# A change to a kernel

A Trainium2 kernel in Tile. Each change is traced through the code before it is run; then its result is given, and at the end why.

## The inputs

From the reference program:

~~~python
kernel_name = 'mk_gnn_resnorm_d1_gnn_128_55a191'
def setup_inputs(seed: int = 0):
    np.random.seed(seed)
    _w = jnp.asarray
    def _rec_inputs():
        import jax
        import jax.numpy as jnp
        _gk = jax.random.key(seed)
        x = -1.785e-05 + 0.08841 * jax.random.normal(jax.random.fold_in(_gk, 1), (50000, 128), jnp.float32)
        _s = jax.random.randint(jax.random.fold_in(_gk, 2), (400000,), 0, 50000, jnp.int32)
        _d = jax.random.randint(jax.random.fold_in(_gk, 3), (400000,), 0, 50000, jnp.int32)
        _loop = jnp.arange(50000, dtype=jnp.int32)
        src = jnp.concatenate([_s, _d, _loop])
        dst = jnp.concatenate([_d, _s, _loop])
        _o = jnp.argsort(dst, stable=True)
        src = src[_o]
        dst = dst[_o]
        edge_type_16 = jax.random.randint(jax.random.fold_in(_gk, 12), (850000,), 0, 16, jnp.int32)
        return x, src, dst, edge_type_16
    x, src, dst, edge_type_16 = _rec_inputs()
    def _L0_gnn_setup():
        import jax, jax.numpy as jnp
        import numpy as np
        N_ENT = 50000
        N_REL = 16
        N_BASES = 8
        H_DIM = 128
        N_EDGES = 800000
        def _rgcn_layer(h, src, dst, rel, basis, w_comp, loop_w, bias):
            W = jnp.einsum('rb,bio->rio', w_comp, basis)
            seg = dst.astype(jnp.int32) * N_REL + rel.astype(jnp.int32)
            agg = jax.ops.segment_sum(h[src], seg, num_segments=N_ENT * N_REL)
            agg = agg.reshape(N_ENT, N_REL, -1)
            msg = jnp.einsum('nri,rio->no', agg, W)
            out = msg + h @ loop_w + bias
            return jax.nn.relu(out)
        key = jax.random.key(seed)
        ks = jax.random.split(key, 12)
        s = 1.0 / np.sqrt(H_DIM)
        inp = {'entity_emb': jax.random.normal(ks[0], (N_ENT, H_DIM), jnp.float32) * s, 'basis1': jax.random.normal(ks[1], (N_BASES, H_DIM, H_DIM), jnp.float32) * s, 'w_comp1': jax.random.normal(ks[2], (N_REL, N_BASES), jnp.float32) * (1.0 / np.sqrt(N_BASES)), 'loop_w1': jax.random.normal(ks[3], (H_DIM, H_DIM), jnp.float32) * s, 'bias1': jnp.zeros((H_DIM,), jnp.float32), 'basis2': jax.random.normal(ks[4], (N_BASES, H_DIM, H_DIM), jnp.float32) * s, 'w_comp2': jax.random.normal(ks[5], (N_REL, N_BASES), jnp.float32) * (1.0 / np.sqrt(N_BASES)), 'loop_w2': jax.random.normal(ks[6], (H_DIM, H_DIM), jnp.float32) * s, 'bias2': jnp.zeros((H_DIM,), jnp.float32), 'src': jax.random.randint(ks[7], (N_EDGES,), 0, N_ENT, jnp.int32), 'dst': jax.random.randint(ks[8], (N_EDGES,), 0, N_ENT, jnp.int32), 'rel_type': jax.random.randint(ks[9], (N_EDGES,), 0, N_REL, jnp.int32)}
        return inp
    _L0_gnn_all = _L0_gnn_setup()
    _L0_gnn_in = {k: v for k, v in _L0_gnn_all.items() if k in ('basis1', 'w_comp1', 'loop_w1', 'bias1', 'basis2', 'w_comp2', 'loop_w2', 'bias2', )}
    del _L0_gnn_all
    return {
        "x": x,
        "src": src,
        "dst": dst,
        "edge_type_16": edge_type_16,
        "L0_gnn_basis1": _L0_gnn_in["basis1"],
        "L0_gnn_w_comp1": _L0_gnn_in["w_comp1"],
        "L0_gnn_loop_w1": _L0_gnn_in["loop_w1"],
        "L0_gnn_bias1": _L0_gnn_in["bias1"],
        "L0_gnn_basis2": _L0_gnn_in["basis2"],
        "L0_gnn_w_comp2": _L0_gnn_in["w_comp2"],
        "L0_gnn_loop_w2": _L0_gnn_in["loop_w2"],
        "L0_gnn_bias2": _L0_gnn_in["bias2"],
    }
~~~

## The kernel

This version passes the check below. Parts that the changes do not touch are left out, as marked.

~~~python
import heapq
from contextlib import ExitStack
import concourse.bass as bass
import concourse.tile as tile
from concourse import mybir
from concourse._compat import with_exitstack
from concourse.bass import ds
F32 = mybir.dt.float32
I32 = mybir.dt.int32
BF16 = mybir.dt.bfloat16
U8 = mybir.dt.uint8
U16 = mybir.dt.uint16
AF = mybir.ActivationFunctionType
OP = mybir.AluOpType
AX = mybir.AxisListType
PSUM = bass.MemoryType.PSUM
DRAM = bass.MemoryType.DRAM
P = 128
EPR = 850000
ROW = 10
WINDOWS = (30, 21)
WN = max(WINDOWS)
K = 10
RUN = 672
HALF = K // 2
LIVE = HALF * P
BITS = 6
LK = 64
LBITS = 10
FETCH = 2
AT = 8
PER = 5
Q = AT // 2
BANK = 512
WEIGHTS = AT * PER * 8
BITS_AT_ONCE = 168
# ... lines 37 to 40 left out
NEAR = 128
BATCH = 4
TURN = 3
PARTS = 3
BEHIND = 12
AFTER = 18
AT_ONCE = 4
SHARED = (range(6), (4, 5))
OWN = (range(6), range(4))
WIDE = 1
PARTS_OF = ((0, 3), (3, 5))
# ... lines 52 to 55 left out
def tile_rgcn_resnorm(
    ctx: ExitStack,
    tc: tile.TileContext,
    x: bass.AP,
    edges: bass.AP,
    row_last: bass.AP,
    basis1: bass.AP,
    w_comp1: bass.AP,
    loop_w1: bass.AP,
    bias1: bass.AP,
    basis2: bass.AP,
    w_comp2: bass.AP,
    loop_w2: bass.AP,
    bias2: bass.AP,
    out: bass.AP,
):
    nc = tc.nc
    N, D = x.shape
    NR, NB = w_comp1.shape
    E = edges.shape[1] // 3
    R, M = -(-E // RUN), E - N
    C = -(-M // (K * P))
    NG = -(-R // P)
# ... lines 79 to 85 stand in the diff
        return min(NG - 1, -(-(end + LIVE) * E // (M * RUN * P)) - 1) if j else 0
    assert D == P and N >= P and edges.shape[0] == 1 and AT * NR == P and len(PARTS_OF) == len(WINDOWS) and PARTS_OF[-1][1] == HALF and NB * sum(WINDOWS) <= BANK and WN + K * WN + BITS_AT_ONCE <= BANK and AT * PER * NB == WEIGHTS and PER == HALF and K == 2 * HALF and C >= 4 and M > 0 and N % C == 0 and N % J == 0 and GN == BANK and TURN == 3 and LOOPS <= P and C % BATCH == 1 and C > 4 * BATCH and RUN - LK // 2 == LIVE and 2 * C <= NG * P and N <= 1 << 16 and E % ROW == 0
    full, rest = divmod(N, P)
    U = divisor(full, 15)
    assert E < 1 << 24 and 2 * N < 1 << 24
    dram = ctx.enter_context(tc.tile_pool(name="dram", bufs=1, space=DRAM))
    H1 = dram.tile([N, D], F32, name="H1")
    H1T = dram.tile([P, N], F32, name="H1T")
    OFF = dram.tile([2 * C * len(WINDOWS), 1], I32, name="OFF")
    PM2 = dram.tile([-(-C // BATCH) * P, WEIGHTS], F32, name="PM2")
    CW = dram.tile([2 * NB, NGR * GN], F32, name="CW")
    FULL = dram.tile([2 * NP, 2], F32, name="FULL")
    REL = dram.tile([2 * C, LIVE], U8, name="REL")
    NL = -(-(N + LK) // GN) * GN
    LREL = dram.tile([2 * NL, 1], I32, name="LREL")
    consts = ctx.enter_context(tc.tile_pool(name="consts", bufs=1))
    col = consts.tile([P, P], F32, name="col")
    nc.gpsimd.iota(col, pattern=[[1, P]], base=0, channel_multiplier=0, allow_small_or_imprecise_dtypes=True)
    part = consts.tile([P, 1], F32, name="part")
    nc.gpsimd.iota(part, pattern=[[0, 1]], base=0, channel_multiplier=1, allow_small_or_imprecise_dtypes=True)
# ... lines 106 to 109 left out
    BASIS = consts.tile([P, NB, D], F32, name="basis")
    LOOP = consts.tile([P, D], F32, name="loop")
    BIAS_OF = []
    GIVEN = ((basis1, w_comp1, loop_w1, bias1), (basis2, w_comp2, loop_w2, bias2))
# ... lines 114 to 117 left out
    def matrices(n, engine):
        basis, _, loop_w, _ = GIVEN[n]
        engine.dma_start(BASIS, basis.rearrange("b i o -> i b o"))
        engine.dma_start(LOOP, loop_w)
    def weighed(brief):
# ... lines 123 to 140 left out
        for n, (basis, w_comp, loop_w, bias) in enumerate(GIVEN):
# ... lines 142 to 154 left out
            left, mine = ec, brief.tile([P, NB], F32, name="mine")
# ... lines 156 to 169 left out
    ps_a = ctx.enter_context(tc.tile_pool(name="ps_a", bufs=1, space=PSUM))
    ps_f = ctx.enter_context(tc.tile_pool(name="ps_f", bufs=1, space=PSUM))
    fixed = ps_f.tile([P, BANK], F32, name="fixed")
    ps_n = ctx.enter_context(tc.tile_pool(name="ps_n", bufs=1, space=PSUM))
    grid = fixed[:, :WN]
    nc.vector.tensor_copy(grid, col[:, :WN])
    class Turns:
        def __init__(self, tiles):
            self.tiles, self.held, self.turn = tiles, [None] * len(tiles), {}
        def take(self, read=None, among=None):
            among = tuple(among or range(len(self.tiles)))
            at = among[self.turn.get(among, 0) % len(among)]
            self.turn[among] = self.turn.get(among, 0) + 1
            if self.held[at] is not None:
                self.held[at]()
            self.held[at] = read
            return self.tiles[at]
    class Once:
        def __init__(self, what, *args):
            self.what, self.args = what, args
        def __call__(self):
            what, self.what = self.what, None
            if what is not None:
                what(*self.args)
    banks = Turns([ps_a.tile([P, BANK], F32, name=f"pa{i}") for i in range(6)])
    def gather(to, of, idx):
        return nc.gpsimd.indirect_dma_start(
            out=to, out_offset=None, in_=of, in_offset=bass.IndirectOffsetOnAxis(ap=idx, axis=0)
        )
    def turned(h, m, sb):
        tp = banks.take()
        nc.tensor.transpose(tp[:, :m], h, ident[:m, :m])
        hT = sb.tile([P, P], F32, name="hT")
        nc.scalar.copy(hT[:, :m], tp[:, :m])
        return hT[:, :m]
    def column(j, first, ap):
        return bass.AP(tensor=edges.tensor, offset=edges.offset + j * E + first, ap=ap)
    rows = [consts.tile([P, K, D], F32, name=f"g{i}") for i in range(GATHERS)]
# ... lines 208 to 214 stand in the diff
    odd = consts.tile([P, 1], F32, name="odd")
    picked = consts.tile([P, 5 * NG + 3 * len(ROWS)], F32, name="picked")
    ones = consts.tile([P, 1], F32, name="ones")
    place = consts.tile([P, RUN], F32, name="place")
    bit = fixed[:, WN + K * WN : WN + K * WN + BITS_AT_ONCE].bitcast(I32)
    odd_i = consts.tile([P, 1], I32, name="odd_i")
    nc.gpsimd.iota(odd_i, pattern=[[0, 1]], base=0, channel_multiplier=1)
    nc.vector.tensor_scalar(odd_i, odd_i, 1, None, op0=OP.bitwise_and)
    nc.vector.tensor_copy(odd, odd_i)
    nc.vector.tensor_scalar(apart_by, odd, float(NP), None, op0=OP.mult)
    nc.vector.memset(ones, 1.0)
    nc.gpsimd.iota(place, pattern=[[1, RUN]], base=0, channel_multiplier=0, allow_small_or_imprecise_dtypes=True)
    nc.vector.memset(squares, 0.0)
    nc.vector.memset(picked, 0.0)
    def set_up(pool):
        none = pool.tile([P, LIVE, 2], F32, name="parts").bitcast(I32).rearrange("p e w -> p (e w)")[:, : NL // P]
# ... lines 231 to 233 left out
        yield
    def read(j, to, first, step, length):
        whole = max(0, min(P, (E - length - first) // step + 1))
        at = j * E + first
        if whole:
            nc.sync.dma_start(
                to[:whole], bass.AP(tensor=edges.tensor, offset=edges.offset + at, ap=[[step, whole], [1, length]])
            )
        for row in range(whole, P):
            left = min(E - first - row * step, length)
            if left > 0:
                nc.sync.dma_start(
# ... lines 246 to 264 stand in the diff
        word = pool.tile([P, RUN], I32, name="word")
        d_i = pool.tile([P, RUN + 1], I32, name="d_i")
        r_i = pool.tile([P, RUN], I32, name="r_i")
        ends = r0 * RUN + P * RUN + 1 > E
        if ends:
            nc.vector.memset(word, 0)
            nc.vector.memset(d_i, N)
            nc.vector.memset(r_i, 0)
        read(1, d_i, r0 * RUN, RUN, RUN + 1)
        read(0, word, r0 * RUN, RUN, RUN)
        read(2, r_i, r0 * RUN, RUN, RUN)
        s_i = pool.tile([P, RUN], I32, name="s_i")
        if ends:
            nc.vector.memset(s_i, 0)
        read(0, s_i, r0 * RUN, RUN, RUN)
        if g:
            yield
        halves = word.bitcast(U16).rearrange("p (e h) -> p e h", h=2)
        quarters = word.bitcast(U8).rearrange("p (e q) -> p e q", q=4)
        first = pool.tile([P, 1], F32, name="run_first")
        nc.vector.tensor_copy(first, d_i[:, 0:1])
        k_f = pool.tile([P, RUN], F32, name="k_f")
        nc.vector.tensor_scalar(k_f, d_i[:, :RUN], first, None, op0=OP.subtract)
        filled = nc.scalar.copy(quarters[:, :, 3], r_i)
        loop = pool.tile([P, RUN], F32, name="loop_f")
        nc.vector.tensor_tensor(loop, d_i[:, 1:], d_i[:, :RUN], op=OP.subtract)
        nc.vector.scalar_tensor_tensor(quarters[:, :, 2], loop, 0.0, k_f, op0=OP.is_equal, op1=OP.mult)
        loops = pool.tile([P, 1], F32, name="loops")
        nc.vector.tensor_tensor(loops, d_i[:, RUN:], d_i[:, 0:1], op=OP.subtract)
        taken = pool.tile([P, 1], F32, name="taken")
        if ends:
            nc.vector.tensor_scalar(taken, part, float(m - 1), float(RUN), op0=OP.is_lt, op1=OP.mult)
            some = pool.tile([P, 1], F32, name="some")
            nc.vector.tensor_scalar(
                some, part, float(m - 1), float(min(RUN, E - (r0 + m - 1) * RUN)), op0=OP.is_equal, op1=OP.mult
            )
            nc.vector.tensor_add(taken, taken, some)
            nc.vector.tensor_tensor(taken, taken, loops, op=OP.subtract)
        else:
            nc.vector.tensor_scalar(taken, loops, -1.0, float(RUN), op0=OP.mult, op1=OP.add)
        to = pool.tile([P, 1], F32, name="to")
        nc.vector.scalar_tensor_tensor(to, part, float(RUN), first, op0=OP.mult, op1=OP.subtract)
        nc.vector.tensor_scalar(to, to, float(r0 * RUN), 0.0, op0=OP.add, op1=OP.max)
        to_i = pool.tile([P, 1], I32, name="to_i")
        nc.vector.scalar_tensor_tensor(to_i, to, float(NP - LIVE), apart_by, op0=OP.min, op1=OP.add)
        full = pool.tile([P, LIVE, 2], F32, name="full")
        nc.vector.memset(full, 0.0)
        for h in range(2):
            nc.sync.dma_start(
# ... lines 314 to 320 stand in the diff
        both = pool.tile([P, LIVE], F32, name="both")
        nc.vector.scalar_tensor_tensor(
            both, quarters[:, :LIVE, 3], float(1 << 16), quarters[:, :LIVE, 2], op0=OP.mult, op1=OP.add
        )
        nc.vector.scalar_tensor_tensor(full[:, :, 1], both, first, real, op0=OP.add, op1=OP.mult)
# ... lines 326 to 333 stand in the diff
        yield from loops_of(g, pool, m, d_i, k_f, r_i, loop, loops, asked)
        nc.vector.scalar_tensor_tensor(
            k_f, loop, 1.0, loop, op0=OP.mult, op1=OP.mult, accum_out=squares[:, g : g + 1]
        )
        yield
        itself = s_i.bitcast(F32)
        nc.vector.tensor_tensor(itself, s_i, d_i[:, :RUN], op=OP.is_equal)
        yield
        nc.vector.scalar_tensor_tensor(
            itself, loop, 1.0, itself, op0=OP.is_equal, op1=OP.mult, accum_out=picked[:, 5 * g : 5 * g + 1]
        )
        yield
        nc.vector.tensor_scalar(
            picked[:, 5 * g + 1 : 5 * g + 2], taken, float(LIVE), None, op0=OP.is_le
        )
        nc.vector.tensor_scalar(
            picked[:, 5 * g + 2 : 5 * g + 3], loops, float((1 << BITS) - 1), None, op0=OP.is_le
        )
        before = [ROWS[j + 1] for j in range(len(ROWS) - 1) if needed(j) < g]
        nc.vector.tensor_scalar(
            picked[0:1, 5 * g + 3 : 5 * g + 4],
            d_i[0:1, 0:1],
            float(r0 * RUN - max(before, default=0) * LIVE),
            None,
            op0=OP.is_le,
        )
        yield
    def loops_of(g, pool, m, d_i, k_f, r_i, loop, loops, asked):
        word = pool.tile([P, RUN], I32, name="word")
        halves = word.bitcast(U16).rearrange("p (e h) -> p e h", h=2)
        nc.scalar.activation(halves[:, :, 0], r_i, AF.Identity, bias=1.0)
        nc.vector.tensor_tensor(k_f, place, k_f, op=OP.subtract)
# ... lines 366 to 372 stand in the diff
        )
        to = pool.tile([P, 1], I32, name="l_to")
        nc.vector.scalar_tensor_tensor(to, odd, float(NL), d_i[:, 0:1], op0=OP.mult, op1=OP.add)
        yield
# ... lines 377 to 384 stand in the diff
    def rows_of(j, pool):
        r0 = ROWS[j]
        m = (ROWS[j + 1] if j + 1 < len(ROWS) else 2 * C) - r0
        parts = [pool.tile([P, LIVE, 2], F32, name=name) for name in ("full", "parts")]
        for h in range(2):
            nc.sync.dma_start(
                parts[h][:m],
                FULL[h * NP + r0 * LIVE : h * NP + (r0 + m) * LIVE].rearrange("(p e) w -> p e w", e=LIVE),
            )
        if j:
            yield
        srcf = pool.tile([P, LIVE], F32, name="both")
        nc.vector.tensor_tensor(srcf[:m], parts[0][:m, :, 0], parts[1][:m, :, 0], op=OP.add)
        node = pool.tile([P, RUN], I32, name="word")[:, :LIVE]
        nc.vector.tensor_tensor(node[:m], parts[0][:m, :, 1], parts[1][:m, :, 1], op=OP.add)
        halves = node.bitcast(U16).rearrange("p (e h) -> p e h", h=2)
        yield
        def put(of, to):
            by_row = to[:, r0 * HALF : (r0 + m) * HALF].rearrange("e (r k) -> e k r", k=HALF)
            by_chunk = to[:, r0 * HALF : (r0 + m) * HALF].rearrange("e (c k) -> e c k", k=K)
            for k0 in range(0, HALF, BANK // P):
                n = min(BANK // P, HALF - k0)
                tp = banks.take()
# ... lines 408 to 415 left out
                for k in range(n):
                    j0, j1 = next((j0, j1) for j0, j1 in PARTS_OF if k0 + k < j1)
                    at = 2 * j0 + k0 + k - j0
# ... lines 419 to 424 left out
        begin = pool.tile([P, len(WINDOWS)], F32, name="begin")
# ... lines 426 to 447 left out
        if (r0 + m) * LIVE > M:
            last = pool.tile([P, 1], F32, name="last")
# ... lines 450 to 452 left out
            beyond = pool.tile([P, LIVE, 2], F32, name="parts").rearrange("p e w -> p (e w)")[:, :LIVE]
# ... lines 454 to 469 left out
        nc.gpsimd.iota(
            away[:, :cs],
            pattern=[[N // C, cs]],
            base=r0 // 2 * (N // C),
# ... lines 474 to 478 left out
        for i, (most, op) in enumerate(((-NEAR, OP.is_ge), (NEAR, OP.is_le))):
            at = 5 * NG + len(ROWS) * (1 + i) + j
# ... lines 481 to 512 left out
    def normed(t, k, m, to, sb):
# ... lines 514 to 520 left out
        yield
# ... lines 522 to 524 left out
        nc.vector.scalar_tensor_tensor(nm[:m], mv[:m, :, 0], -1.0, rs[:m], op0=OP.mult, op1=OP.mult)
        yield
        for j in range(k):
            nc.scalar.activation(to[:, j, :], t[:, j, :], AF.Identity, bias=nm[:m, j : j + 1], scale=rs[:m, j : j + 1])
    def chunked():
        with (
            tc.tile_pool(name="pr", bufs=1) as pr,
            tc.tile_pool(name="hp", bufs=2) as hp,
            tc.tile_pool(name="sb", bufs=1) as sb,
        ):
            def ks(c):
                return min(K, -(-M // P) - c * K)
            def nodes(g):
# ... lines 538 to 543 stand in the diff
                return of[g * GN : g * GN + nodes(g) * J, :].rearrange("(p j) d -> p j d", j=J)
            class Weights:
                def __init__(self, c, n):
                    self.c, self.n = c, n
                    self.m = min(AT, 2 * (C - c)) * NR
                    self.keep = Once(self.kept)
                def load(self):
                    c, m = self.c, self.m
                    self.offs = hp.tile([1, BATCH * EACH], I32, name="offs")
                    some = min(BATCH, C - c) * EACH
                    nc.sync.dma_start(
                        self.offs[:, :some], OFF[c * EACH : c * EACH + some].rearrange("(p k) o -> p (k o)", p=1)
# ... lines 556 to 560 left out
                    self.rel = hp.tile([P, LIVE], U8, name="rel", bufs=1)
                    nc.sync.dma_start(
                        self.rel[:m],
                        bass.AP(
                            tensor=REL.tensor,
                            offset=REL.offset + 2 * c * LIVE,
# ... lines 567 to 569 left out
                def compare(self):
# ... lines 571 to 586 left out
                def kept(self):
                    for n in range(2):
                        pm = hp.tile([P, WEIGHTS], F32, name="pm") if n == 0 else hp.tile([P, WEIGHTS], F32, name="pm2", bufs=1)
                        for po, (j0, j1) in zip(self.po, PARTS_OF):
                            size = AT * (j1 - j0) * NB
                            nc.scalar.copy(
                                pm[:, AT * j0 * NB : AT * j1 * NB], po[:, n * size : (n + 1) * size]
                            )
                        if n == 0:
                            self.pm = pm
                        else:
                            c = self.c // BATCH
                            nc.sync.dma_start(PM2[c * P : (c + 1) * P, :], pm)
            class Group:
                def __init__(self, g, of, n, copied):
                    self.g, self.of, self.n, self.copied = g, of, n, copied
# ... lines 603 to 612 stand in the diff
                        nc.sync.dma_start(self.hT[:, :cnt], H1T[:, g * GN : g * GN + cnt])
                        return
                    end = min(N, (g + 1) * GN)
                    while stored[0] < min(NG, -(-(end + NEAR) * E // (N * RUN * P))):
                        next(coming)
                    loaded[0] = end
                    self.rel = hp.tile([P, GN], I32, name="lrel", bufs=1)
                    nc.sync.dma_start(
                        self.rel[:LOOPS, :cnt],
                        bass.AP(
                            tensor=LREL.tensor, offset=LREL.offset + g * GN, ap=[[NL, 2], [0, PARTS * NR], [1, cnt]]
                        ),
# ... lines 625 to 627 left out
                def turn(self):
                    m = self.m
                    self.po = banks.take(self.keep, SHARED[self.n])
                    for j in range(J):
                        nc.tensor.transpose(self.po[:, j * P : j * P + m], self.h[:m, j, :], ident[:m, :m])
                def turned(self):
                    nc.scalar.copy(
                        self.hT[:, : self.cnt].rearrange("d (p j) -> d j p", j=J),
                        self.po.rearrange("p (j e) -> p j e", j=J)[:, :, : self.m],
                    )
                def compare(self):
                    cnt = self.cnt
# ... lines 640 to 643 left out
                def combine(self):
                    self.comb = banks.take(self.combined)
                    nc.tensor.matmul(
                        self.comb[: 2 * NB, : self.cnt],
                        split[:LOOPS].rearrange("r n b -> r (n b)"),
                        self.is_rel[:LOOPS, : self.cnt],
# ... lines 650 to 652 left out
                def stored_comb(self):
                    cnt, at = self.cnt, self.g * GN
                    comb = hp.tile([P, GN], I32, name="lrel", bufs=1).bitcast(F32)[: 2 * NB]
                    nc.scalar.copy(comb[:, :cnt], self.comb[: 2 * NB, :cnt])
                    nc.sync.dma_start(CW[:, at : at + cnt], comb[:, :cnt])
                def widen(self, b):
                    self.wide[b] = sb.tile([P, AT_ONCE, GN], F32, name="wide", bufs=WIDE)
                    nc.sync.dma_start(
                        self.wide[b][:, :, : self.cnt],
                        bass.AP(
                            tensor=CW.tensor,
                            offset=CW.offset + (self.n * NB + b) * NGR * GN + self.g * GN,
                            ap=[[0, P], [NGR * GN, AT_ONCE], [1, self.cnt]],
                        ),
                    )
                def lay(self, b):
                    self.laid[b] = banks.take(self.owns[b], SHARED[self.n])
                    nc.scalar.copy(self.laid[b][:, : self.cnt], self.hT[:, : self.cnt])
# ... lines 671 to 704 stand in the diff
                    nc.scalar.activation(self.oT[:, :cnt], self.pn[:, :cnt], AF.Relu, bias=BIAS_OF[n])
                    if n == 0:
                        nc.sync.dma_start(H1T[:, g * GN : g * GN + cnt], self.oT[:, :cnt])
                    else:
                        self.xw = sb.tile([P, J, D], F32, name="rows")
                        nc.sync.dma_start(self.xw[: self.m], of_group(x, g))
                def back(self):
                    m = self.m
                    self.po = banks.take(self.kept, SHARED[self.n])
                    by_place = self.oT[:, : self.cnt].rearrange("o (p j) -> o j p", j=J)
                    for j in range(J):
                        nc.tensor.transpose(self.po[:m, j * D : (j + 1) * D], by_place[:, j, :], ident)
                def store(self, step):
                    g, m = self.g, self.m
                    if step == 0:
                        rows_back = self.po[:m].rearrange("p (j d) -> p j d", j=J)
                        self.t = sb.tile([P, J, D], F32, name="t")[:m]
                        if self.n == 0:
                            nc.scalar.copy(self.t, rows_back)
                            nc.sync.dma_start(of_group(H1, g), self.t)
                        else:
                            nc.vector.tensor_tensor(self.t, rows_back, self.xw[:m], op=OP.add)
                            self.norm = normed(self.t, J, m, self.t, sb)
                            next(self.norm)
                    elif self.n and step == 1:
                        next(self.norm)
                    elif self.n and step == 2:
                        done(self.norm)
                        nc.sync.dma_start(of_group(out, g), self.t)
                def planned(self, queue, free):
                    def later(when, *what):
                        queue(max(when, BEHIND) if self.g else when, *what)
                    from_chunk = -(-(self.g * GN - NEAR) // (N // C)) - 1
# ... lines 738 to 745 stand in the diff
                        later(went - 48, self.combine)
# ... lines 747 to 777 stand in the diff
            next(first_rows)
            next(first_rows)
            index = {}
            def indexed(n, b, copy):
                first_of, end_of = b * AHEAD * K, min(C, (b + 1) * AHEAD) * K
                index[n, b] = hp.tile([P, AHEAD * K], I32, name="index", bufs=3)
                return copy(index[n, b][:, : end_of - first_of], src[:, first_of:end_of])
            placed = indexed(0, 0, nc.vector.tensor_copy)
            beginning = ExitStack()
            beginning.enter_context(tc.issue_after(placed.ins))
            with tc.issue_after(filled.ins):
                weighed(pr)
            done(rest_of_set_up)
            done(first_rows)
            ready = [0]
            def later_rows():
                g = 0
                for j in range(1, len(ROWS)):
                    while g < needed(j):
                        g += 1
                        yield from runs(g, pr, lambda: loaded[0])
                        stored[0] = g + 1
                    yield from rows_of(j, pr)
# ... lines 801 to 808 left out
            for n, of in enumerate((x, H1)):
                def hot_of(c):
                    pm = batches[c // BATCH].pm
                    own = fixed[:, WN : WN + K * WN].rearrange("e (k w) -> e k w", w=WN)
                    nc.vector.tensor_tensor(
                        own,
                        grid[:, None, :].to_broadcast([P, K, WN]),
                        key[:, c * K : (c + 1) * K, None].to_broadcast([P, K, WN]),
                        op=OP.is_equal,
                    )
                    hot, at = hp.tile([P, 2 * NB * sum((j1 - j0) * w for (j0, j1), w in zip(PARTS_OF, WINDOWS))], F32, name="hot", bufs=3), 0
                    parts = []
                    for (j0, j1), w in zip(PARTS_OF, WINDOWS):
                        some = 2 * (j1 - j0)
                        part = hot[:, at : at + some * NB * w].rearrange("e (t b w) -> e t b w", b=NB, w=w)
                        at += some * NB * w
                        first_pm = (AT * j0 + c % BATCH * some) * NB
                        nc.vector.tensor_tensor(
                            part,
                            pm[:, first_pm : first_pm + some * NB].rearrange("e (t b) -> e t b", b=NB)[:, :, :, None].to_broadcast([P, some, NB, w]),
                            own[:, 2 * j0 : 2 * j1, None, WN - w :].to_broadcast([P, some, NB, w]),
                            op=OP.mult,
                        )
                        parts.append(part)
                    hots[c] = parts
                def add(c, half, i, pa):
                    which = (c % BATCH * 2 + half) * len(WINDOWS) + i
                    if (n, c // BATCH) != loaded_for[0]:
                        loaded_for[0] = n, c // BATCH
                        some = min(BATCH, C - c) * EACH
# ... lines 839 to 845 stand in the diff
                        into,
                        pa[:, before : before + NB * w].rearrange("d (b w) -> d b w", w=w),
                        into,
                        op=OP.add,
                    )
                hots, behind, copied, events = {}, [], [0], []
                def added_up_to(i):
                    while behind and behind[0][0] <= i + BEHIND:
                        add(*behind.pop(0)[1])
                def later(time, what, *args):
                    heapq.heappush(events, (time, len(order), what, args))
                    order.append(None)
                order = []
                def go_on(now):
                    while events and events[0][0] <= now:
                        _, _, what, args = heapq.heappop(events)
                        what(*args)
                batches = [Weights(c, n) for c in range(0, C, BATCH)]
                batches[0].load()
                if n == 0:
                    batches[0].compare()
# ... lines 867 to 871 left out
                for batch in batches[1:]:
                    when = K * (batch.c - 3) + PER + 3
                    later(when - 44, batch.load)
                    if n == 0:
                        later(when - 34, batch.compare)
                        later(when - AFTER, batch.multiply)
                        later(when, batch.keep)
                groups = [Group(g, of, n, copied) for g in range(NGR)]
                free = 0
                for one in groups:
                    free = one.planned(later, free)
                if n:
                    later(30, matrices, 1, nc.sync)
                for c in range(C):
                    if (c + FETCH + 3) % AHEAD == 0 and c + FETCH + 3 < C:
                        indexed(n, (c + FETCH + 3) // AHEAD, nc.scalar.copy)
                    if n == 0 and c == C - AHEAD // 2:
                        indexed(1, 0, nc.scalar.copy)
                    if n == 0 and c:
                        next(coming, None)
                        while ready[0] + 1 < len(ROWS) and 2 * min(C, c + FETCH + AHEAD + 4) > ROWS[ready[0] + 1]:
                            next(coming)
                    for to in range(0 if c == 0 else c + FETCH, min(C, c + FETCH + 1)):
                        buffer = (n * C + to) % GATHERS
                        for k in range(ks(to)):
                            gather(rows[buffer][:, k, :], of, index[n, to // AHEAD][:, to % AHEAD * K + k : to % AHEAD * K + k + 1])
                    g = rows[(n * C + c) % GATHERS]
# ... lines 899 to 906 stand in the diff
                        pa = banks.take(Once(added_up_to, last), OWN[n])
                        tiles = [(i, j) for i, (j0, j1) in enumerate(PARTS_OF) for j in range(j0, j1)]
                        tiles = [(i, j) for i, j in tiles if half * PER + j < ks(c)]
                        if c + 1 < C:
                            tiles.reverse()
                        mine = [[t for t in tiles if t[0] == i] for i in range(len(PARTS_OF))]
                        for at in range(PER):
                            if at < len(tiles):
                                i, j = tiles[at]
                                j0, j1 = PARTS_OF[i]
                                w, before = WINDOWS[i], NB * sum(WINDOWS[:i])
                                nc.tensor.matmul(
                                    pa[:, before : before + NB * w],
                                    g[:, half * PER + j, :],
                                    hot[i][:, half * (j1 - j0) + j - j0].rearrange("e b w -> e (b w)"),
                                    start=(i, j) == mine[i][0],
# ... lines 923 to 931 stand in the diff
                        beginning.close()
                    if n == 0 and c == C - 1:
                        done(coming)
                        count_up(pr)
                now = C * K
                while events or behind:
                    added_up_to(now - BEHIND)
                    go_on(now)
                    now += 1
                banks.held = [None] * len(banks.held)
                banks.turn.clear()
            ordered.close()
    def summed():
        L1 = dram.tile([N, D], F32, name="L1")
        L2 = dram.tile([N, D], F32, name="L2")
        with tc.tile_pool(name="io", bufs=2) as io, tc.tile_pool(name="sbf", bufs=2) as sb:
            COMP, BIAS = [], []
            for n, (_, w_comp, _, bias) in enumerate(GIVEN):
                wc = io.tile([P, NR, NB], F32, name=f"comp{n}", bufs=1)
                nc.scalar.dma_start(
                    wc, bass.AP(tensor=w_comp.tensor, offset=w_comp.offset, ap=[[0, P], [NB, NR], [1, NB]])
# ... lines 953 to 957 left out
            before = io.tile([P, P], F32, name="before", bufs=1)
# ... lines 959 to 977 left out
            def load(of, n0, k, m, name):
# ... lines 979 to 982 left out
                op = ps_n.tile([P, BANK], F32, name="pn")[:, :D]
# ... lines 984 to 1008 left out
            def added(h, n, L):
                def block(r0, p):
# ... lines 1011 to 1018 left out
                    to = io.tile([P, ROW], I32, name="to_f")
# ... lines 1020 to 1023 left out
                    for e in range(ROW):
# ... lines 1025 to 1044 left out
                        at = tf[:p, e : e + 1]
                        tp = banks.take()
                        nc.tensor.transpose(tp[:p, :p], at.to_broadcast([p, p]), ident[:p, :p])
                        same = sb.tile([P, P], F32, name="same")
# ... lines 1049 to 1054 left out
                        late = sb.tile([P, 1], F32, name="late")
# ... lines 1056 to 1058 left out
                        op = ps_n.tile([P, BANK], F32, name="pn")[:, :D]
# ... lines 1060 to 1064 left out
                        nc.gpsimd.indirect_dma_start(
                            out=L,
                            out_offset=bass.IndirectOffsetOnAxis(ap=write[:p, 0:1], axis=0),
# ... lines 1068 to 1088 left out
def build(arrays):
# ... lines 1090 to 1092 left out
        nc.dram_tensor(name, a.shape, mybir.dt.from_np(a.dtype), kind="ExternalInput").ap()
        for name, a in arrays.items()
    ]
    args.append(nc.dram_tensor("out_0_dram", arrays["in_x_dram"].shape, F32, kind="ExternalOutput").ap())
# ... lines 1097 to 1099 left out
def laid_out(inputs):
    import numpy as np
    src, dst, rel = (np.asarray(inputs[k]).reshape(-1, EPR) for k in ("src", "dst", "edge_type_16"))
# ... lines 1103 to 1114 left out
~~~

## The check

Each version is built for the chip and then run in the instruction-level simulator with its race detector on. The run must end, and the outputs must be finite and agree with the reference within bounds. A version can fail by a data race, a semaphore race, a deadlock, NaN or inf, wrong values, a read of memory that it has not written, or a refusal by the build. The simulator fills memory that was never written with NaN and refuses most reads of bytes that still belong to an earlier tile. Tile gives a tile its slot at its first write; tiles of one tag take their slots in the order in which the code first writes them, while other ready work may be reordered; a deadlock over slots is found when the kernel is built.

## Change 1, to the kernel above

~~~diff
--- before.py
+++ after.py
@@ -79,7 +79,7 @@
     GN, NGR = J * P, -(-N // (J * P))
     RING = TURN * GN
     LOOPS = 2 * PARTS * NR
-    ROWS = list(range(0, 2 * C, P)) if 2 * C <= P else [0, *range(P - 8, 2 * C, P)]
+    ROWS = list(range(0, 2 * C, P)) if 2 * C <= P else [0, P // 2, *range(P - 14, 2 * C, P)]
     NP = NG * P * LIVE
     def needed(j):
         end = min(2 * C, ROWS[j + 1] if j + 1 < len(ROWS) else 2 * C) * LIVE
@@ -208,7 +208,6 @@
     src = consts.tile([P, 2 * C * HALF], U16, name="src")
     key = consts.tile([P, 2 * C * HALF], U8, name="key")
     ring = consts.tile([P, NB, RING + WN], F32, name="ring")
-    nc.gpsimd.memset(ring, 0.0)
     apart_by = consts.tile([P, 1], F32, name="apart_by")
     bad = consts.tile([1, 1], I32, name="bad")
     squares = consts.tile([P, NG], F32, name="squares")
@@ -246,19 +245,24 @@
                     to[row : row + 1, :left],
                     bass.AP(tensor=edges.tensor, offset=edges.offset + at + row * step, ap=[[left, 1], [1, left]]),
                 )
-    def closed_up(word, low, last, bits, wanted=None):
+    def closed_up(word, low, last, bits, wanted=None, bit=bit):
+        at_once = bit.shape[1]
         for b in range(bits):
             step = 1 << b
             end = last - step
             if wanted is not None:
                 end = min(end, wanted + (1 << bits) - (2 << b))
-            for a in range(0, end, BITS_AT_ONCE):
-                k = min(BITS_AT_ONCE, end - a)
+            for a in range(0, end, at_once):
+                k = min(at_once, end - a)
                 nc.vector.tensor_scalar(
                     bit[:, :k], word[:, a + step : a + step + k], 1 << low + b, None, op0=OP.bitwise_and
                 )
                 moved = nc.vector.copy_predicated(word[:, a : a + k], bit[:, :k], word[:, a + step : a + step + k])
             yield moved
+    def bits_for(g, pool):
+        if g:
+            return bit
+        return pool.tile([P, LIVE, 2], F32, name="parts").bitcast(I32).rearrange("p e w -> p (e w)")
     def runs(g, pool, asked):
         r0 = g * P
         m = min(P, R - r0)
@@ -314,7 +318,7 @@
                 FULL[h * NP + r0 * LIVE : h * NP + (r0 + P) * LIVE].rearrange("(p e) w -> p e w", e=LIVE), full
             )
         yield filled
-        yield from closed_up(word, 16, RUN, BITS)
+        yield from closed_up(word, 16, RUN, BITS, bit=bits_for(g, pool))
         real = pool.tile([P, LIVE], F32, name="real")
         nc.vector.tensor_scalar(real, place[:, :LIVE], taken, None, op0=OP.is_lt)
         nc.vector.tensor_tensor(full[:, :, 0], halves[:, :LIVE, 0], real, op=OP.mult)
@@ -326,8 +330,8 @@
         yield
         nc.gpsimd.indirect_dma_start(
             out=FULL,
-            out_offset=bass.IndirectOffsetOnAxis(ap=to_i[:m], axis=0),
-            in_=full[:m].rearrange("p e w -> p (e w)"),
+            out_offset=bass.IndirectOffsetOnAxis(ap=to_i, axis=0),
+            in_=full.rearrange("p e w -> p (e w)"),
             in_offset=None,
         )
         yield
@@ -366,7 +370,7 @@
         yield
         nc.vector.tensor_tensor(halves[:, :, 1], k_f, loop, op=OP.mult)
         yield
-        yield from closed_up(word, 16, RUN, LBITS, LK)
+        yield from closed_up(word, 16, RUN, LBITS, LK, bit=bits_for(g, pool))
         rel = pool.tile([P, LK], I32, name="l_rel")
         nc.vector.scalar_tensor_tensor(
             rel, col[:, :LK], loops, halves[:, :LK, 0], op0=OP.is_lt, op1=OP.mult
@@ -377,8 +381,8 @@
         nc.vector.tensor_scalar(picked[0:1, 5 * g + 4 : 5 * g + 5], d_i[0:1, 0:1], float(asked()), None, op0=OP.is_ge)
         nc.gpsimd.indirect_dma_start(
             out=LREL,
-            out_offset=bass.IndirectOffsetOnAxis(ap=to[:m], axis=0),
-            in_=rel[:m],
+            out_offset=bass.IndirectOffsetOnAxis(ap=to, axis=0),
+            in_=rel,
             in_offset=None,
         )
         yield
@@ -538,6 +542,8 @@
                 return min(GN, N - g * GN) // J
             def first(g):
                 return max(0, -(-(g * GN - NEAR) // (N // C)) - 1)
+            def behind_of(c):
+                return BEHIND if c < C - 2 else PER
             def final(g):
                 return min(C - 1, ((g + 1) * GN - 1 + NEAR) // (N // C))
             def of_group(of, g):
@@ -603,10 +609,16 @@
                     self.m, self.cnt = nodes(g), nodes(g) * J
                     self.at = g % TURN * GN
                     self.wide, self.laid, self.made = {}, {}, False
+                    self.late = n == 0 and g < TURN
+                    self.tail = g >= NGR - 2
+                    size = self.cnt * 3 // 4 // P * P if g == NGR - 2 else P
+                    self.parts = ((0, size), (size, self.cnt)) if self.tail else ((0, self.cnt),)
+                    self.relued = Once(self.relu)
                     self.owns = {b: Once(self.own, b) for b in range(0, NB, AT_ONCE)}
                     self.keep, self.kept = Once(self.turned), Once(self.store, 0)
                     self.combined = Once(self.stored_comb)
                 def load(self):
+                    assert self.g >= TURN or self.n or not started
                     g, n, m, cnt = self.g, self.n, self.m, self.cnt
                     self.hT = sb.tile([P, GN], F32, name="hT", bufs=4)
                     if n:
@@ -671,34 +683,40 @@
                 def own(self, b):
                     cnt = self.cnt
                     assert self.g < TURN or self.copied[0] > self.g - TURN
+                    into = ring[:, b : b + AT_ONCE, self.at : self.at + cnt]
+                    wide = self.wide.pop(b)[:, :, :cnt]
                     nc.vector.tensor_tensor(
-                        ring[:, b : b + AT_ONCE, self.at : self.at + cnt],
-                        self.wide.pop(b)[:, :, :cnt],
+                        wide if self.late else into,
+                        wide,
                         self.laid.pop(b)[:, None, :cnt].to_broadcast([P, AT_ONCE, cnt]),
                         op=OP.mult,
                     )
+                    if self.late:
+                        nc.vector.tensor_tensor(into, into, wide, op=OP.add)
                     self.made = b == NB - AT_ONCE
                 def copy(self):
                     g, cnt, at = self.g, self.cnt, self.at
+                    assert self.made
                     if g and at == 0:
                         nc.vector.tensor_tensor(ring[:, :, :WN], ring[:, :, :WN], ring[:, :, RING:], op=OP.add)
                         nc.vector.memset(ring[:, :, RING:], 0.0)
-                    if final(g) == C - 1:
+                    if self.tail:
                         self.sums = ring[:, :, at : at + cnt]
                     else:
                         self.sums = sb.tile([P, NB, GN], F32, name="own")[:, :, :cnt]
                         nc.scalar.copy(self.sums, ring[:, :, at : at + cnt])
                     self.copied[0] = g + 1
-                def base(self, b):
-                    if b == 0:
-                        self.pn = ps_n.tile([P, BANK], F32, name="pn")
+                def base(self, b, a, e):
+                    if b == a == 0:
+                        if self.g == NGR - 1:
+                            self.pn = banks.take(self.relued, SHARED[self.n])
+                        else:
+                            self.pn = ps_n.tile([P, BANK], F32, name="pn")
                     nc.tensor.matmul(
-                        self.pn[:, : self.cnt], BASIS[:, b, :], self.sums[:, b, :], start=b == 0, stop=False
-                    )
-                def loop(self):
-                    nc.tensor.matmul(
-                        self.pn[:, : self.cnt], LOOP, self.hT[:, : self.cnt], start=False, stop=True
-                    )
+                        self.pn[:, a:e], BASIS[:, b, :], self.sums[:, b, a:e], start=b == 0, stop=False
+                    )
+                def loop(self, a, e):
+                    nc.tensor.matmul(self.pn[:, a:e], LOOP, self.hT[:, a:e], start=False, stop=True)
                 def relu(self):
                     g, n, cnt = self.g, self.n, self.cnt
                     self.oT = sb.tile([P, GN], F32, name="oT")
@@ -738,8 +756,20 @@
                     start = K * from_chunk - 4
                     end = max(K * final(self.g) + K - 1 + BEHIND, free - AFTER + 1)
                     went = start - 2
-                    if self.n == 0:
-                        later(went - 78, self.load)
+                    if self.late:
+                        begin = K + 2 + (2 * K + 6) * self.g
+                        queue(begin, self.load)
+                        queue(begin + 4, self.turn)
+                        queue(begin + 10, self.compare)
+                        queue(begin + 12, self.combine)
+                        queue(begin + 16, self.keep)
+                        queue(begin + 24, self.combined)
+                        for i, b in enumerate(range(0, NB, AT_ONCE)):
+                            queue(begin + 28 + 10 * i, self.widen, b)
+                            queue(begin + 32 + 10 * i, self.lay, b)
+                            queue(begin + 38 + 10 * i, self.owns[b])
+                    elif self.n == 0:
+                        later(max(went - 78, 9 * K), self.load)
                         later(went - 66, self.turn)
                         later(went - 66 + BEHIND, self.keep)
                         later(went - 62, self.compare)
@@ -747,31 +777,53 @@
                         later(went - 48 + BEHIND, self.combined)
                     else:
                         later(went - 40, self.load)
-                    for i, b in enumerate(range(0, NB, AT_ONCE)):
+                    for i, b in enumerate(range(0, 0 if self.late else NB, AT_ONCE)):
                         later(went - 30 + 14 * i, self.widen, b)
                         later(went - 24 + 14 * i, self.lay, b)
                         later(went - 16 + 14 * i, self.owns[b])
+                    if self.tail:
+                        for a, e in self.parts:
+                            last = min(C - 1, (self.g * GN + e - 1 + NEAR) // (N // C))
+                            when = K * last + K - 1 + behind_of(last) + 1
+                            if a == 0:
+                                later(when, self.copy)
+                            for b in range(NB):
+                                later(when + b // 2, self.base, b, a, e)
+                            when += NB // 2
+                            later(when, self.loop, a, e)
+                        later(when + 1, self.relued)
+                        later(when + 2, self.back)
+                        later(when + 3, self.kept)
+                        for step in range(1, 3 if self.n else 1):
+                            later(when + 3 + step, self.store, step)
+                        return when
                     later(end, self.copy)
                     for b in range(NB):
-                        later(end + AFTER + 2 * b, self.base, b)
+                        later(end + AFTER + 2 * b, self.base, b, 0, self.cnt)
                     end += AFTER + 2 * NB
-                    later(end, self.loop)
-                    later(end + BEHIND, self.relu)
-                    later(end + BEHIND + AFTER, self.back)
-                    later(end + 2 * BEHIND + AFTER, self.kept)
+                    later(end, self.loop, 0, self.cnt)
+                    apart, after = (PER, PER) if self.g == NGR - 3 else (BEHIND, AFTER)
+                    later(end + apart, self.relued)
+                    later(end + apart + after, self.back)
+                    later(end + 2 * apart + after, self.kept)
                     for step in range(1, 3 if self.n else 1):
-                        later(end + 2 * BEHIND + AFTER + 3 * step, self.store, step)
-                    return end + BEHIND
+                        later(end + 2 * apart + after + 3 * step, self.store, step)
+                    return end + apart
             def done(steps):
                 for _ in steps:
                     pass
-            loaded, stored = [0], [1]
+            loaded, stored, started = [0], [1], [True]
             loaded_for = [None]
             at_reg = [nc.vector.alloc_register(f"at{i}") for i in range(BATCH * EACH)]
             rest_of_set_up = set_up(pr)
             next(rest_of_set_up)
             first_runs = runs(0, pr, lambda: 0)
             filled = next(first_runs)
+            with tc.issue_after(filled.ins):
+                for b in range(NB):
+                    nc.scalar.activation(
+                        ring[:, b, :], ones[:, 0:1].to_broadcast([P, RING + WN]), AF.Copy, scale=0.0
+                    )
             for _ in range(BITS + 2):
                 next(first_runs)
             first_rows = rows_of(0, pr)
@@ -839,7 +891,7 @@
                         nc.vector.load(at_reg[:some], batches[c // BATCH].offs[0:1, :some])
                     if half == 0:
                         for one in groups:
-                            assert not first(one.g) <= c <= final(one.g) or one.made
+                            assert not first(one.g) <= c <= final(one.g) or one.made or one.late
                     w, before = WINDOWS[i], NB * sum(WINDOWS[:i])
                     into = ring[:, :, ds(nc.vector.snap(at_reg[which], min_val=0, max_val=RING - 1), w)]
                     nc.vector.tensor_tensor(
@@ -899,8 +951,6 @@
                     if c == 0:
                         hot_of(0)
                         hot_of(1)
-                        if n == 0:
-                            done(first_runs)
                     hot = hots.pop(c)
                     for half in range(2):
                         last = c * K + (half + 1) * PER - 1
@@ -923,9 +973,14 @@
                                     stop=(i, j) == mine[i][-1],
                                 )
                             if at == PER - 1:
-                                behind.extend((last + BEHIND, (c, half, i, pa)) for i in range(len(PARTS_OF)) if mine[i])
+                                behind.extend((last + behind_of(c), (c, half, i, pa)) for i in range(len(PARTS_OF)) if mine[i])
                             now = c * K + half * PER + at
                             added_up_to(now - BEHIND)
+                            if n == 0 and c == 0:
+                                for _ in range(2 if now < K - 1 else P):
+                                    if next(first_runs, started) is started:
+                                        started.clear()
+                                        break
                             if c or now == K - 1:
                                 go_on(now)
                     if n == 0 and c == 3:
~~~

### Trace

1. The hunks, in order.
- `ROWS` gains a block at `P // 2`; later blocks start at `P - 14`.
- The GpSimd memset of `ring` goes.
- `closed_up` takes a `bit` argument; `bits_for(0)` gives an SBUF tile of tag `parts`, [P, 1280] I32, in place of the PSUM `bit`. Both calls use it.
- The scatters into `FULL` and `LREL` use all 128 partitions instead of `[:m]`.
- `behind_of`, `late`, `tail`, `parts`, `relued`, and an assert in `load`.
- `own` multiplies in place into `wide` and adds into `ring` when late.
- `copy` asserts `made`; tail groups read `ring` directly.
- `base` and `loop` work on columns a:e; the last group takes `pn` from `banks`.
- `planned` gets new times.
- `ring` is zeroed by ScalarE from `ones`.
- `first_runs` is drained inside chunk 0's matmul loop.

2. Sizes. E = 850000, M = 800000, C = 625, N // C = 80, R = ceil(850000/672) = 1265, NG = 10, GN = 512, J = 4, NGR = 98. The last run group has r0 = 1152, m = 113. NP = 819200, NL = ceil(50064/512)·512 = 50176.

3. `ROWS` = [0, 64, 114, 242, ..., 1138]. Block sizes are 64, 50, 128s, and 1250 − 1138 = 112, all even and at most P. `needed(0)` is 0, and with 64 rows block 0 now asks less of run group 0. `needed(1)`: (114·640 + 640)·850000/(800000·86016) = 0.91, so 0. Run group 0 holds 86016 edges, about 80950 without loops, above 72960. `picked` is sized from `len(ROWS)`; the count lines are left out.

4. Is `ring` written before its first read? `ones` is set by `nc.vector.memset(ones, 1.0)` in the constants. Eight activations write 0·1 over `ring[:, b, :]`, RING + WN = 1566 columns each, which is the whole tile. The source is finite, so the result is 0. Tile orders the later `add` and `own` after these writes.

5. SBUF `bit` at g = 0. `at_once` = 1280; b = 0 gives end = 671, one trip with k = 671, reading `word[:, 1:672]`. That fits. `copy_predicated` has its SBUF inputs all starting at partition 0, the condition the Trainium skill, "VectorE: DVE Perf Modes", gives for the back end. With one trip, the mask and the data are both taken from the word before the move, ascending, as in each chunked trip. The one `parts` slot passes in code order: `none`, the first `bit`, `rows_of(0)`, the second `bit`. Does `none` release without waiting on later code? Its body is left out; the reset of `LREL` must sit before the first yield or after it, and this is not decided here.

6. Scatter into `FULL`, partitions 113 to 127 of g = 9. `ends` holds, so `d_i` = N, `taken` = 0, `real` = 0, `full` = 0. `to` = (1152 + p)·672 − 50000: p = 113 gives 800080, p = 127 gives 809488 + 640, below NP − LIVE = 818560. Same-parity rows step by 1344 > 640, so no overlap among them. Row 112 is even, starts at 1264·672 − first, about 799440, and reaches 800080; p = 114 starts at 800752. Row 111 is odd and ends about 799450, before p = 113. Zeros land on zeros beyond M. In bounds and disjoint.

7. Scatter into `LREL`, same partitions. `to` = odd·NL + `d_i[:, 0:1]` = N or NL + N; each row is LK = 64 long, and 50064 ≤ 50176, in bounds. But seven even partitions (114 to 126) name row 50000, and eight odd ones name row 100176: one DMA writes the same bytes several times. The Trainium skill, "DMA: Bandwidth & Descriptors", states that scatter indices must be unique within a DMA, and that one writer's data lands. For these partitions `loops` = N − N = 0, so `rel` is 0 in every writer.

8. Does that overlap real data? Row 112 covers edges 849408 to 849999, 592 edges, about 35 nodes, so first is about 49965 and `loops` = N − first. Its 64 words run to about 50029, overlapping [50000, 50064). In that overlap the column is at least `loops`, so `is_lt` gives 0; words below 50000 are touched by row 112 alone in the even half. Row 111 starts near 49925 and ends near 49989. Values are the same whichever writer lands. The overlap is inside one instruction, and whether the race detector marks that, the Trainium skill does not say.

9. Draining `first_runs`. At c = 0, two steps per `now` for 0 to 8, then up to P at 9, where the generator ends and `started` is cleared before `go_on(9)`. Late loads queue at 12, 38, 64, after the `LREL` scatter of g = 0, which covers about 5000 nodes. Group 3 loads at max(158 − 78, 90) = 90, after group 2. `asked()` is 0.

10. Late groups. Group 0 owns at 50 and 60, group 1 at 76 and 86, group 2 at 102 and 112. Copies fall at 10·final + 21: final(0) = 639 // 80 = 7 gives 91; final(1) = 14 gives 161; both after `made`. `wide` has one slot: widen 40, own 50, widen 50, with the own queued first; group 1 widens at 66. Group 3: went = 164, widen 134, own 148 and 162, after copy 0 at 91. Correcting step 9: load is max(86, 90) = 90, the same. Adding into a zeroed ring commutes with the chunk adds. `hT` has 4 slots: group 4 loads near 156, while group 0 loops at 125. In layer 2 `late` is false and `own` overwrites.

11. Tail. Group 96: cnt 512, size 384, parts (0,384), (384,512). Group 97: cnt 336, parts (0,128), (128,336). Group 96 part 1: last = 49663 // 80 = 620, when = 6222, bases 6222 to 6225, loop 6226. Part 2: last = 49791 // 80 = 622, when = 6242. Chunk 622's adds are due at 6241. Group 97 part 1: last = 49919 // 80 = 623, when 6245, adds due by 6244; part 2: last 624, when 6255, adds due 6254.

12. Two `start=True` in one bank. The Trainium skill, "PSUM — Partial Sum Buffer", says the second clears the bits over the bank and leaves the data. Part 1's `loop` precedes part 2's first base in both groups (6226 < 6242, 6249 < 6255), so finished sums stay and `relu` reads them.

13. Could group 97's bank be retaken early, firing `relued`? In layer 2, SHARED is banks 4, 5. Takes after 6245: group 96's `back` at 6248 gets the other bank, kept at 6249; group 97's `back` at 6261 follows `relued` at 6260. In layer 1 the six-bank counter sees the same two takes and that of `count_up`, and OWN[0] shares that counter with one take at 6245; no wrap of six. `ps_n`: group 95 copies at 6171, loops 6205, relu 6210, before 6222. The wrap add is at group 96 (at = 0): group 95's overhang is complete by 6171, and it precedes the bases.

14. Weighing. No certain fault appears. The repeated rows of the `LREL` scatter are the riskiest access; `rel` being zero past `loops` closes it for values. A slot cycle on `parts` rests on unseen lines. The forecast is a pass, with a race report on that scatter as the main alternative.

Verdict before the run: it passes the check (chance of passing: 66 in 100).

### Result

The version failed with a data race.

~~~text
RaceCondition: Single-core race (core 0)
WRITE(LREL_64) without proper synchronization with prior op WRITE(LREL_64) that updates DMASW5_49 to 5904, but this WRITE only waited on DMASW5_49 >= 5888. Both are SDMA packets (numbered per (queue, engine) ring, over the whole run, in the order their producers registered them): prior is packet #2953 on SWDGE queue 0 (qPoolDynamic) engine 12; current is packet #2955 on SWDGE queue 0 (qPoolDynamic) engine 12: same ring (engine 12), but no packet from #2953 up to (not including) #2955 carries DMB or WB, and a bit on the later packet itself orders nothing before it. Remedy: DMB or WB on the earl [cut]
Prior Instruction I-22253 :  PL DMACopy wait:S[DVE_49]>=3823 out=[dt.int32@LREL_64_set:[[1, 100352], [1, 1]]] in=[dt.int32@l_rel_22182_set:[[64, 128], [1, 64]], dt.int32@l_to_22184_set:[[1, 128], [1, 1]], R[Pool_last_index_22251]] queue=qPoolDynamic mode=Copy oob_is_err=True cce_op=AluOpType.bypass single_packet=False ant_dge_precooked=False  update:S[DMASW5_49]+=16
Current Instruction I-22253 :  PL DMACopy wait:S[DVE_49]>=3823 out=[dt.int32@LREL_64_set:[[1, 100352], [1, 1]]] in=[dt.int32@l_rel_22182_set:[[64, 128], [1, 64]], dt.int32@l_to_22184_set:[[1, 128], [1, 1]], R[Pool_last_index_22251]] queue=qPoolDynamic mode=Copy oob_is_err=True cce_op=AluOpType.bypass single_packet=False ant_dge_precooked=False  update:S[DMASW5_49]+=16
~~~

## Trying a fix

Steps 7 and 8 found the overlap and left its race verdict open. Instruction I-22253, the 128-row scatter into `LREL`, is both prior and current: its packets #2953 and #2955 on engine 12 write common bytes unordered. Only `to[:m]` and `rel[:m]` drop the padding rows; `FULL` stays disjoint.

~~~diff
--- before.py
+++ after.py
@@ -382,6 +382,6 @@
         nc.gpsimd.indirect_dma_start(
             out=LREL,
-            out_offset=bass.IndirectOffsetOnAxis(ap=to, axis=0),
-            in_=rel,
+            out_offset=bass.IndirectOffsetOnAxis(ap=to[:m], axis=0),
+            in_=rel[:m],
             in_offset=None,
         )
~~~

With m = 113 in the last group, no row names node 50000 as padding, and rows of equal parity start about 80 nodes apart against 64 words each, so the writes are disjoint as in the passing kernel. The scatter into `FULL` keeps 128 rows, spaced 1344 against 640. No space is added. What remains is a second fault that the race report hid, most likely in the tail groups' shared PSUM bank or their new times. Chance of passing: 80 in 100.

The patched version passed the check.

The run confirms that `to[:m]` and `rel[:m]` cure the fault for the check by removing the overlapping writes; it proves no other hunk alone, and the patched version was not run on a chip. The patch gives up the 128-row `LREL` scatter; `FULL` needs no mending. "spaced 1344 against 640" is true of the padding rows; live rows of one parity start about 1265 apart, still disjoint.

## Why change 1 failed

The Trainium skill, "DMA: Bandwidth & Descriptors", gives the deciding rule: no wait can go between two writes of one DMA, so its destination should name each element once. Two writes are unordered on one ring and across engines alike, and here the check holds to this although both carry zeros in the overlap. Before the change `[:m]` kept the padding rows out, and live rows of one parity start about 79 nodes apart (2·672/17), more than LK = 64. The overlapping words are all zero.

On a chip. Only the checker objects to this; by the code and the pages no harm to the result on a chip follows (not run).

The trace in hindsight. Steps 7 and 8 found the repeated rows, and their counts hold. Step 8 left open whether the race detector marks the overlap, and step 14's "No certain fault appears" is false, as is the verdict built on it. Its sentence "`rel` being zero past `loops` closes it for values" is true but does not settle the check. The check fails here on unordered writes to the same bytes, although both write zeros there, and the page cited in step 7 says that no semaphore wait can go between two writes of one DMA. With `d_i` = N in fifteen partitions the overlap occurs on every schedule. Step 14 did name a race report on that scatter as "the main alternative", but it should have ranked above a pass.

One count is off: in step 10 group 4 loads at 224 − 78 = 146, not "near 156", still after 125. The patched version keeps the widened `FULL` scatter and the use of `parts` and passes, so step 6's finding that the rows are disjoint held and the slot cycle that step 5 left open did not occur.

To carry over. When a scatter is widened to padding partitions, compute each one's destination range. Ranges that overlap within one DMA are an unordered write pair even when all writers carry the same value.
